# A change to a kernel

A Trainium2 kernel in raw Bass. Each change is traced through the code before it is run; then its result is given, and at the end why.

## The inputs

The reference program's inputs, by name, type and shape:

~~~text
x: float32 [2, 128, 256]
ctx_1024: float32 [2, 2048, 128]
mask_BxS2_bf1: bool [2, 2048]
L0_xattn_Wq: float32 [256, 2048]
L0_xattn_Wk: float32 [128, 1024]
L0_xattn_Wv: float32 [128, 1024]
L0_xattn_Wo: float32 [2048, 256]
L0_attn_W_in: float32 [256, 512]
L0_attn_conv_w: float32 [256, 256, 4]
L0_attn_conv_b: float32 [256]
L0_attn_W_x: float32 [256, 160]
L0_attn_W_dt: float32 [128, 256]
L0_attn_b_dt: float32 [256]
L0_attn_A_log: float32 [256, 16]
L0_attn_D: float32 [256]
L0_attn_W_out: float32 [256, 256]
L0_ffn_w1: float32 [1024, 256]
L0_ffn_w2: float32 [256, 1024]
L1_xattn_Wq: float32 [256, 256]
L1_xattn_bq: float32 [256]
L1_xattn_Wk: float32 [128, 256]
L1_xattn_bk: float32 [256]
L1_xattn_Wv: float32 [128, 256]
L1_xattn_bv: float32 [256]
L1_xattn_Wkv_dca: float32 [128, 512]
L1_xattn_bkv_dca: float32 [512]
L1_xattn_qn_w: float32 [16]
L1_xattn_qn_b: float32 [16]
L1_xattn_kn_w: float32 [16]
L1_xattn_kn_b: float32 [16]
L1_xattn_kn_dca_w: float32 [16]
L1_xattn_kn_dca_b: float32 [16]
L1_xattn_Wo: float32 [256, 256]
L1_xattn_bo: float32 [256]
L1_attn_qkv: float32 [256, 768]
L1_attn_o_proj: float32 [256, 256]
L1_attn_gamma: float32 [256]
L1_attn_beta: float32 [256]
L1_ffn_gate_W_packed: int32 [2048, 128]
L1_ffn_gate_scales: float32 [2048, 8]
L1_ffn_up_W_packed: int32 [2048, 128]
L1_ffn_up_scales: float32 [2048, 8]
L1_ffn_down_W_packed: int32 [256, 1024]
L1_ffn_down_scales: float32 [256, 64]
L2_xattn_Wq: float32 [256, 2048]
L2_xattn_Wk: float32 [128, 1024]
L2_xattn_Wv: float32 [128, 1024]
L2_xattn_Wo: float32 [2048, 256]
L2_attn_q_w: float32 [256, 256]
L2_attn_q_b: float32 [256]
L2_attn_k_w: float32 [256, 256]
L2_attn_k_b: float32 [256]
L2_attn_v_w: float32 [256, 256]
L2_attn_v_b: float32 [256]
L2_attn_o_w: float32 [256, 256]
L2_attn_o_b: float32 [256]
L2_attn_q_norm_gamma: float32 [16]
L2_attn_q_norm_beta: float32 [16]
L2_attn_k_norm_gamma: float32 [16]
L2_attn_k_norm_beta: float32 [16]
L2_ffn_norm_w: float32 [256]
L2_ffn_router_w: float32 [32, 256]
L2_ffn_w1: float32 [32, 256, 256]
L2_ffn_w2: float32 [32, 128, 256]
L2_ffn_sg: float32 [256, 256]
L2_ffn_su: float32 [256, 256]
L2_ffn_sd: float32 [256, 256]
L3_xattn_Wq: float32 [256, 2048]
L3_xattn_Wk: float32 [128, 1024]
L3_xattn_Wv: float32 [128, 1024]
L3_xattn_Wo: float32 [2048, 256]
L3_attn_in_proj_w: float32 [1288, 256]
L3_attn_out_proj_w: float32 [256, 512]
L3_attn_D: float32 [8]
L3_attn_dt_bias: float32 [8]
L3_attn_A_log: float32 [8]
L3_attn_bnorm_w: float32 [128]
L3_attn_cnorm_w: float32 [128]
L3_attn_ln_w: float32 [256]
L3_attn_ln_b: float32 [256]
L3_ffn_gate_w: float32 [8, 256]
L3_ffn_w13: float32 [8, 512, 256]
L3_ffn_w2: float32 [8, 256, 256]
L3_ffn_sw1: float32 [256, 256]
L3_ffn_sw2: float32 [256, 256]
L3_ffn_sw3: float32 [256, 256]
L3_ffn_expert_bias: float32 [8]
~~~

## The kernel

This version passes the check below. Parts that the changes do not touch are left out, as marked.

~~~python
from collections import namedtuple
from contextlib import ExitStack
import numpy as np
import concourse.bass as bass
from concourse import mybir
from concourse.alu_op_type import AluOpType as ALU
ACT = mybir.ActivationFunctionType
AX_X = mybir.AxisListType.X
F32 = mybir.dt.float32
BF16 = mybir.dt.bfloat16
F16 = mybir.dt.float16
I32 = mybir.dt.int32
U8 = mybir.dt.uint8
P = 128
B = 2
D = 256
DC = D // P
# ... lines 18 to 42 left out
def begin(nc, stack, dram):
# ... lines 44 to 58 left out
    k.hm = sb("hm", [P, 16])
# ... lines 60 to 68 left out
    k.ps = stack.enter_context(nc.psum_tensor("ps", [P, 8, 512], F32))
# ... lines 70 to 85 left out
        last = k.nc.vector.bn_stats(k.stats[:, b, :], x[:, b, :])
    chain(last)
    for b in range(B):
        last = k.nc.vector.bn_aggr(k.mv[:, b, :], k.stats[:, b, :])
# ... lines 90 to 98 left out
        last = nc.vector.tensor_scalar(out[:, b, :], x[:, b, :], k.mv[:, b, 0:1], k.rstd[:, 0, b:b + 1],
                                       ALU.subtract, ALU.mult)
# ... lines 101 to 126 left out
def keep_busy(k, bank, count, data=None):
# ... lines 128 to 130 left out
def xT_tensor(k, pe, src, bank, n, cols=None):
# ... lines 132 to 140 left out
def load(k, sp, slot, names):
    sem = (k.g.w_loaded0, k.g.w_loaded1)[slot]
    at = 0
    for name in names:
# ... lines 145 to 151 left out
        elif src.shape[0] == 8:
# ... lines 153 to 199 left out
def xattn_layer(k, name, slot, loaded, stage_loads):
    nc, g = k.nc, k.g
    n = k.ln
    ps = k.ps
# ... lines 204 to 208 left out
    with ExitStack() as stack:
        def sb(nm, shape, dt=F32):
            return stack.enter_context(nc.sbuf_tensor(f"{name}_{nm}", shape, dt))
        s = semaphores(nc, stack, name, "wq0 wq1 wv0 wv1 out_done qT_psum qT_ready qk_psum qk_high qk_ready s_ready "
# ... lines 213 to 257 left out
        with nc.Block() as block:
# ... lines 259 to 306 left out
            def _(pe):
# ... lines 308 to 313 left out
                def q_project(i, j, first):
                    if first and opening:
                        pe.wait_ge((g.first_w0, g.first_w1)[j], 16)
                    elif first:
# ... lines 318 to 327 left out
                def qk_project(i, j):
                    pe.wait_ge(s.qT_ready, 2 * i + j + 1)
# ... lines 330 to 442 left out
            def _(act):
# ... lines 444 to 446 left out
                def q_copy(i, j):
                    act.wait_ge(s.qT_psum, 2 * i + j + 1)
                    nc.scalar.copy(qT[:].rearrange("p h t -> p (h t)"), PREP).then_inc(s.qT_ready, 1)
# ... lines 450 to 554 left out
            def _(dve):
# ... lines 556 to 563 left out
                def any_key():
                    nc.vector.tensor_reduce(anyone[:], mask32, AX_X, ALU.max).then_inc(s.mask_ready, 1)
# ... lines 566 to 677 left out
def mamba_layer(k, name, slot, loaded, stage_loads):
    nc, g, ps, n = k.nc, k.g, k.ps, k.ln
# ... lines 680 to 685 left out
    with ExitStack() as stack:
# ... lines 687 to 715 left out
        with nc.Block() as block:
# ... lines 717 to 720 left out
            def _(pool):
# ... lines 722 to 728 left out
                nc.gpsimd.tensor_copy(sel, three[:].rearrange("p (n o) -> p n o", o=1)
                                      .broadcast_to([COPIES, 2 * MN, P])).then_inc(s.sel_ready, 1)
# ... lines 731 to 871 left out
            def _(dve):
# ... lines 873 to 901 left out
                def inputs(unit):
                    half, c = units[unit]
                    dve.wait_ge(s.b_psum, half + 1)
                    nc.vector.tensor_tensor(h[:, unit, :, :], z[:, c:c + 1, :].broadcast_to([P, NHALF, T]), low,
# ... lines 906 to 958 left out
def bit_layer(k, name, slot, loaded, stage_loads):
    nc, g, ps, n = k.nc, k.g, k.ps, k.ln
# ... lines 961 to 963 left out
    with ExitStack() as stack:
# ... lines 965 to 982 left out
        with nc.Block() as block:
# ... lines 984 to 1053 left out
            def _(dve):
# ... lines 1055 to 1061 left out
                def act_scale(j, b, src):
                    chain(nc.vector.tensor_reduce(am[:, j, b:b + 1], src, AX_X, ALU.max, apply_absolute_value=True))
# ... lines 1064 to 1087 left out
def causal_layer(k, name, slot, loaded, stage_loads):
    nc, g, ps, n = k.nc, k.g, k.ps, k.ln
    qkv, wo, gamma, beta = pieces(k, slot, (DC * 3 * D, DC * D, DC, DC))
    qkv, wo = c3(qkv, DC), c3(wo, DC)
    with ExitStack() as stack:
# ... lines 1093 to 1106 left out
        with nc.Block() as block:
# ... lines 1108 to 1184 left out
            def _(dve):
# ... lines 1186 to 1194 left out
                nc.vector.tensor_reduce(mx[:], p[:], AX_X, ALU.max, negate=True).then_inc(s.m_ready, 1)
# ... lines 1196 to 1211 left out
    nc, g, ps, n = k.nc, k.g, k.ps, k.ln
# ... lines 1213 to 1351 left out
NH, HW = 16, 16
H_EPS = 1e-6
HS = 0.25
def over_heads(v, heads=NH):
    return v.rearrange("p (a d) -> p a d", a=1).broadcast_to([P, heads, HW])
def per_head(v):
    return v.rearrange("p (h a) -> p h a", a=1).broadcast_to([v.shape[0], v.shape[1], HW])
def heads_layer(k, name, slot, loaded, stage_loads):
    nc, g, ps, n = k.nc, k.g, k.ps, k.ln
# ... lines 1361 to 1363 left out
    with ExitStack() as stack:
        def sb(nm, shape, dt=F32):
            return stack.enter_context(nc.sbuf_tensor(f"{name}_{nm}", shape, dt))
        s = semaphores(nc, stack, name, "q_psum v_psum v_ready h_ready sub_ready sq_ready var_ready std_ready qk_ready qkT_psum qT_ready "
# ... lines 1368 to 1381 left out
        with nc.Block() as block:
# ... lines 1383 to 1386 left out
            def _(pe):
# ... lines 1388 to 1413 left out
                def scores(u):
                    b, c, half = u // 4, u // 2 % 2, u % 2
                    pe.wait_ge(s.qT_ready, b + 1)
# ... lines 1417 to 1460 left out
            def _(act):
# ... lines 1462 to 1470 left out
                def queries(b):
                    act.wait_ge(s.qkT_psum, b + 1)
                    nc.scalar.activation(flat(qT[:, b, :, :]), ps[:, 4 + b, 0:DC * P], ACT.Identity,
                                         bias=cols[:, 2:3], scale=cols[:, 0:1]).then_inc(s.qT_ready, 1)
# ... lines 1475 to 1483 left out
                for u in range(GROUPS):
# ... lines 1485 to 1494 left out
                    elif u == 1:
                        keys(1, 2, 5)
                    elif u == 2:
# ... lines 1498 to 1501 left out
            def _(dve):
# ... lines 1503 to 1505 left out
                nc.vector.tensor_scalar(hs[:, 0, :], k.hm[:, 0:8], cols[:, 1:2], None, ALU.mult).then_inc(s.h_ready, 1)
                nc.vector.tensor_scalar(hs[:, 1, :], k.hm[:, 0:8], cols[:, 3:4], None, ALU.mult).then_inc(s.h_ready, 1)
                def both(b):
                    return qk[:, b, :, :, :].rearrange("p j h d -> p (j h) d")
                for b in range(B):
# ... lines 1511 to 1516 left out
                    chain(nc.vector.tensor_reduce(mean, both(b), AX_X, ALU.add))
                    chain(nc.vector.tensor_scalar(mean, mean, 1.0 / HW, None, ALU.mult))
                    nc.vector.tensor_tensor(both(b), both(b), per_head(mean), ALU.subtract).then_inc(s.sub_ready, 1)
                for b in range(B):
                    var = st[:, b, 1, :]
                    dve.wait_ge(s.sq_ready, b + 1)
                    chain(nc.vector.tensor_reduce(var, sq[:, b, :, :], AX_X, ALU.add))
                    nc.vector.tensor_scalar(var, var, 1.0 / HW, H_EPS, ALU.mult, ALU.add).then_inc(s.var_ready, 1)
                dve.wait_ge(s.sub_ready, B)
                for b in range(B):
                    var = st[:, b, 1, :]
                    dve.wait_ge(s.std_ready, b + 1)
                    chain(nc.vector.reciprocal(var, var))
                    nc.vector.tensor_tensor(both(b), both(b), per_head(var), ALU.mult).then_inc(s.qk_ready, 1)
# ... lines 1531 to 1537 left out
                def centre(u):
                    dve.wait_ge(s.s_psum, u + 1)
                    sc = c3(ps[:, 6 + u % 2, :], 4)
                    chain(nc.vector.tensor_reduce(mx[:, u, :], sc, AX_X, ALU.max))
                    if u >= 2:
                        dve.wait_ge(s.pT_psum, u - 1)
                    nc.vector.tensor_tensor(p[:, u % 2, :, :], sc,
                                            mx[:, u, :].rearrange("p (h a) -> p h a", a=1).broadcast_to([P, 4, P]),
                                            ALU.subtract).then_inc(s.p_cent, 1)
                centre(0)
                for u in range(GROUPS):
# ... lines 1549 to 1552 left out
                    chain(nc.vector.tensor_reduce(rs[:, u, :], p[:, u % 2, :, :], AX_X, ALU.add))
# ... lines 1554 to 1556 left out
                    nc.vector.tensor_tensor(o[:, b, h0:h0 + 4, :], c3(ps[:, 3, h0 * HW:(h0 + 4) * HW], 4),
                                            per_head(rs[:, u, :]), ALU.mult).then_inc(s.o_ready, 1)
# ... lines 1559 to 1568 left out
def moe_layer(k, name, slot, loaded, stage_loads):
    nc, g, ps, n = k.nc, k.g, k.ps, k.ln
# ... lines 1571 to 1573 left out
    with ExitStack() as stack:
# ... lines 1575 to 1606 left out
        with nc.Block() as block:
# ... lines 1608 to 1719 left out
            def _(dve):
# ... lines 1721 to 1748 left out
                chain(nc.vector.tensor_reduce(mx[:], lg, AX_X, ALU.max))
                nc.vector.tensor_tensor(sc[:], lg, mx[:].rearrange("p (b a) -> p b a", a=1).broadcast_to([P, B, ME]),
# ... lines 1751 to 1767 left out
                chain(nc.vector.tensor_reduce(mx[:], sc[:], AX_X, ALU.add))
# ... lines 1769 to 1773 left out
                def wide(v):
                    return v.rearrange("p (b a) -> p b a", a=1).broadcast_to(full)
# ... lines 1776 to 1778 left out
                kth = best[:, :, MTOP - 1:MTOP].broadcast_to(full)
# ... lines 1780 to 1787 left out
                chain(nc.vector.tensor_reduce(need[:], gt[:], AX_X, ALU.add))
# ... lines 1789 to 1793 left out
                chain(nc.vector.tensor_reduce(total[:], gt[:], AX_X, ALU.add))
# ... lines 1795 to 1811 left out
LAST = 16
# ... lines 1813 to 1824 left out
def fine_xattn_layer(k, name, slot, loaded, stage_loads):
    nc, g, ps, n = k.nc, k.g, k.ps, k.ln
# ... lines 1827 to 1834 left out
    with ExitStack() as stack:
        def sb(nm, shape, dt=F32):
            return stack.enter_context(nc.sbuf_tensor(f"{name}_{nm}", shape, dt))
        s = semaphores(nc, stack, name, "wc_ready b_split b_ready w_high w_low pool_done set "
                 "kv_psum sq_ready v_ready var_ready std_ready kn_ready k_high k_low turned0 turned1 q_turned "
                 "q_psum q_added q_centred q_squared qvar qstd qn_ready q1_ready q2_ready q_high q_stacked aux_ready qT_psum qT_ready "
                 "d_psum d_centred d_squared dvar dstd dn_ready dT_psum dT_ready dm_ready vrep_psum vb_ready ds_psum dcent dexp dp_ready "
# ... lines 1842 to 1861 left out
        qsq = late[:, 512:1024].rearrange("p (n d) -> p n d", d=HW)
        q2 = late[:, 1024:1536].rearrange("p (n d) -> p n d", d=HW)
        kvd = late[0:B * LAST, 1536:2048].rearrange("p (j h d) -> p j h d", j=2, h=NH)
        qstack = late[:, 2560:3584].bitcast(F16).rearrange("p (n a d) -> p n a d", a=4, d=HW)
        kdm = wkv.rearrange("p (a h y) -> p a h y", a=B * DC, h=8)
        dsq = wdca[0:B * LAST, 0:D].rearrange("p (h d) -> p h d", h=NH)
        vdb = flat(wq).rearrange("p (b c h d) -> p b c h d", b=B, c=DC, h=8)
        pd = flat(k.xn[:]).rearrange("p (n y) -> p n y", y=LAST)
# ... lines 1870 to 1872 left out
        qb = sb("qb", [P, B * NH])
        kst = sb("kst", [P, 2, FGR * NH])
        dst = sb("dst", [B * LAST, 2, NH])
        sel = sb("sel", [B * LAST, B, P])
        kdT = sb("kdT", [P, DC, B, LAST])
        dmx = sb("dmx", [P, 2 * NH])
        onesh = sb("onesh", [2, P], F16)
        eps = sb("eps", [P, 2])
        ctx_end = sb("ctx_end", [P, 2, B, LAST], F16)
        gone = sb("gone", [P, NH], F16)
        wm = sb("wm", [P, 2, NH])
        mx = sb("mx", [P, 2, 4, 4])
        mm = sb("mm", [P, 4])
        mh = sb("mh", [P, 8], F16)
        osb = sb("osb", [P, P])
        rr = sb("rr", [P, 4])
        part = sb("part", [P, 4, HW])
        oT = sb("oT", [P, DC, B, P])
        S_BANK = (4, 5, 6)
        ST_BANK = (0, 1, 2)
        O_BANK = (7, 3)
        turned = (s.turned0, s.turned1)
        def banks(gi):
            return ps[:, 2 * (gi % 2):2 * (gi % 2) + 2, :].rearrange("p t (h e) -> p t h e", h=NH)
        def half(which):
            return slice(64 * which, 64 * which + 64)
        with nc.Block() as block:
            @block.sync
            def _(sp):
                stage_loads(sp)
                for gi in range(GROUPS):
                    tile = FGR * gi
                    if gi == GROUPS * 3 // 4:
                        sp.wait_ge(s.q_turned, 16)
                        sp.wait_ge(s.qT_psum, 1)
                        sp.wait_ge(s.dT_psum, 1)
                        sp.wait_ge(s.vrep_psum, 1)
                    sp.wait_ge(s.k_low, gi + 1)
# ... lines 1911 to 1917 stand in the diff
                                               qstack.rearrange("p n a d -> p (n a d)")).then_inc(s.q_turned, 16)
            @block.gpsimd
            def _(pool):
                done = Chain(pool, s.pool_done, 0)
                nc.gpsimd.memset(onesh[:], 1.0).then_inc(s.set, 1)
                nc.gpsimd.tensor_copy(ctx_end[:], k.ctxT[:, :, :, CTX - LAST:])
                nc.gpsimd.memset(eps[:, 0:1], H_EPS * QUP * QUP)
                nc.gpsimd.memset(eps[:, 1:2], H_EPS).then_inc(s.set, 1)
                pool.wait_ge(s.b_ready, 1)
                done(nc.gpsimd.memset(kstack[:, :, :, :, 2, :].rearrange("p u t h d -> p (u t h) d"), 0.0))
                for j in range(4):
                    nc.gpsimd.memset(kstack[:, :, :, j::4, 2, j:8:4].rearrange("p u t h d -> p (u t) h d"), -M_UNIT)
                nc.gpsimd.memset(kstack[:, :, :, :, 2, 8:10].rearrange("p u t h d -> p (u t h) d"), 1.0)
                done(nc.gpsimd.memset(gone[:], 0.0))
                done(nc.gpsimd.affine_select(out=gone[:], in_=gone[:], compare_op=ALU.is_ge, fill=-AWAY, base=P - LAST - 1,
                                             pattern=[[0, NH]], channel_multiplier=-1))
                done(nc.gpsimd.memset(qstack[:, :, 2, :], 0.0))
                nc.gpsimd.memset(qstack[:, :, 2, 10:11], AWAY).then_inc(s.set, 1)
                for b in range(B):
                    last = nc.gpsimd.tensor_copy(sel[:, b, :].rearrange("p (h y) -> p h y", h=8),
                                                 k.ident[0:B * LAST, b * LAST:(b + 1) * LAST]
                                                 .rearrange("p (a y) -> p a y", a=1).broadcast_to([B * LAST, 8, LAST]))
                last.then_inc(s.set, 1)
                nc.gpsimd.memset(v_heads[:, :, :, HW:], 1.0)
                nc.gpsimd.memset(v[:, :, NH * (HW + 1):], 0.0)
                def row_of(w):
                    return w.rearrange("p (a n) -> p a n", a=1).broadcast_to([P, B, D])
                qr = q.rearrange("p b h d -> p b (h d)")
                for gi in range(GROUPS):
                    pool.wait_ge(s.k_high, gi + 1)
                    mine = kstack[:, gi % 2, :, :, :, :].rearrange("p t h a d -> p (t h) a d")
                    high = mine[:, :, 0, :]
                    if gi % (GROUPS // B) == GROUPS // B - 1:
                        nc.gpsimd.tensor_copy(kstack[:, 1, 1, :, 2, 10], gone[:])
                    if gi == GROUPS // B + 1:
                        nc.gpsimd.memset(kstack[:, 1, 1, :, 2, 10:11], 0.0)
# ... lines 1954 to 1974 stand in the diff
                return G, at, pair, which, S_BANK[task % 3]
            @block.tensor
            def _(pe):
                wait_weights(k, pe, slot, loaded)
                def products(gi):
                    if gi >= 2:
                        pe.wait_ge(s.kn_ready, gi - 1)
                        pe.wait_ge(s.v_ready, gi - 1)
                    for t in range(FGR):
                        tile = FGR * gi + t
                        for a, (cp, wpart) in enumerate(PARTS):
                            nc.tensor.matmul(ps[:, 2 * (gi % 2) + t, :],
                                             k.ctxT[:, cp, tile // KT, tile % KT * P:(tile % KT + 1) * P],
                                             wp[:, wpart, :], start=(a == 0), stop=False)
                def offsets(gi):
                    for t in range(FGR):
                        last = nc.tensor.matmul(ps[:, 2 * (gi % 2) + t, :], onesh[:], brow, start=False, stop=True)
                    last.then_inc(s.kv_psum, 1)
                def scores(first, end):
                    for task in range(first, end):
                        G, at, pair, which, bank = s_task(task)
                        b, a = G // 4, 2 * (G % 4) + pair
                        ahead = task + 1 if which == 0 and task + 1 < end else task
                        if ahead >= 3:
                            pe.wait_ge(s.s_read, ahead - 2)
                        nc.tensor.matmul(ps[:, bank, :], qs[half(which), b, a, :],
                                         ks[b][half(which), 4 * at:4 * at + 4, a, :],
                                         start=True, stop=True).then_inc(s.s_ready, 1)
                def maxima_turned(G):
                    pe.wait_ge(s.m_ready, G + 1)
                    if G >= 2:
                        pe.wait_ge(s.o_ready, G - 1)
                    if G == 1:
                        pe.wait_ge(s.do_ready, 1)
                    if G == 5:
                        pe.wait_ge(s.oT_ready, 1)
                    for j in (32, 96):
                        last = nc.tensor.matmul(ps[j:j + 8, O_BANK[G % 2], 0:P], mh[:], k.identh[:], start=True, stop=True)
# ... lines 2013 to 2022 left out
                    for i in range(4):
                        for which in range(2):
                            last = nc.tensor.matmul(ps[:, ST_BANK[(first + which) % 3], i * P:(i + 1) * P],
                                                    ks[b][half(which), 4 * at + i, a, :], qs[half(which), b, a, :],
                                                    start=True, stop=True)
                            if i == 3:
                                last.then_inc(s.st_ready, 1)
                def mix(step, part_):
                    G, at = step // 4, step % 4
                    pe.wait_ge(s.p_ready, 4 * step + 4)
                    for i in (2 * part_, 2 * part_ + 1):
                        for j in range(4):
                            h = 4 * (G % 4) + j
                            last = nc.tensor.matmul(ps[32 * j:32 * j + 32, O_BANK[G % 2], 0:P],
                                                    v[:, G // 4 * KT + 4 * at + i, h * (HW + 1):h * (HW + 1) + 32],
                                                    pt[step % 3][:, j, i, :], start=(at == 0 and i == 0),
                                                    stop=(at == 3 and i == 3), skip_group_check=True)
                    if part_:
                        last.then_inc(s.mixed, 1)
                def turn_mixed(G, bank):
                    pe.wait_ge(s.o_copied, G + 1)
                    nc.tensor.transpose(ps[:, bank, 0:P], osb[:], k.ident[:]).then_inc(s.o_psum, 1)
                def turn_out(G, b, cs, bank):
                    pe.wait_ge(s.o_ready, G + 1)
                    for c in cs:
                        last = nc.tensor.transpose(ps[:, bank, c * P:(c + 1) * P], o[:, b, c * P:(c + 1) * P], k.ident[:])
                    last.then_inc(s.oT_psum, 1)
                def project(b, c):
                    return nc.tensor.matmul(ps[:, 7, b * D:(b + 1) * D], oT[:, c, b, :], wo[:, c, :],
                                            start=(c == 0), stop=(c == DC - 1), skip_group_check=True)
                keep_busy(k, 7, 12)
                pe.wait_ge(s.w_low, 1)
                products(0)
                products(1)
                pe.wait_ge(s.b_ready, 1)
                pe.wait_ge(s.set, 1)
                offsets(0)
                offsets(1)
                keep_busy(k, 7, 5)
                for gi in range(GROUPS):
                    if gi == EARLY:
                        pe.wait_ge(s.q_turned, 16)
                        for p in range(2):
                            pe.wait_ge(turned[p], 16 * GROUPS // 4)
                    if gi >= EARLY:
# ... lines 2068 to 2074 stand in the diff
                                last = nc.tensor.matmul(ps[:, 7, b * D:(b + 1) * D], k.xnT[:, c, b * P:(b + 1) * P],
                                                        wq[:, c, :], start=(c == 0), stop=(c == DC - 1))
                        last.then_inc(s.q_psum, 1)
                    if gi + 2 < GROUPS:
                        products(gi + 2)
                        offsets(gi + 2)
                    if gi == 0:
                        xT_tensor(k, pe, k.xn, 4, n)
                    if gi == 2:
                        pe.wait_ge(s.w_low, 2)
                        pe.wait_ge(s.set, 2)
                        for a, (cp, wpart) in enumerate(PARTS):
# ... lines 2087 to 2093 stand in the diff
                                                       kvd[:, 0, 8 * c:8 * c + 8, :].rearrange("p h d -> p (h d)"),
                                                       k.ident[0:B * LAST, 0:B * LAST])
                        last.then_inc(s.dT_psum, 1)
                        pe.wait_ge(s.set, 4)
                        for b in range(B):
# ... lines 2099 to 2105 stand in the diff
                                last = nc.tensor.transpose(ps[:, 4, c * T + b * P:c * T + (b + 1) * P],
# ... lines 2107 to 2113 stand in the diff
                        for b in range(B):
                            for c in range(DC):
                                at = DC * b + c
                                last = nc.tensor.matmul(ps[:, 7, at * P:(at + 1) * P], qT[:, c, b * P:(b + 1) * P],
                                                        kdm[:, at, :, :].rearrange("p h y -> p (h y)"), start=True, stop=True)
                        last.then_inc(s.ds_psum, 1)
                def turn_last():
                    pe.wait_ge(s.dp_ready, 1)
                    for at in range(B * DC):
                        last = nc.tensor.transpose(ps[:, 3, at * P:(at + 1) * P],
                                                   pd[:, 8 * at:8 * at + 8, :].rearrange("p h y -> p (h y)"), k.ident[:])
                    last.then_inc(s.dpT_psum, 1)
                def mix_last():
                    pe.wait_ge(s.dpT_ready, 1)
                    for b in range(B):
                        for c in range(DC):
                            last = nc.tensor.matmul(ps[:, 3, b * D + c * P:b * D + (c + 1) * P], pdT[:, b, c, :],
                                                    vdb[:, b, c, :, :].rearrange("p h d -> p (h d)"), start=True, stop=True)
                    last.then_inc(s.do_psum, 1)
                scores(15, 18)
                pe.wait_ge(s.dcent, 1)
                maxima_turned(0)
                scores(18, 20)
                for p in range(2):
                    pe.wait_ge(turned[p], 16 * GROUPS // 2)
                pe.wait_ge(s.kn_ready, GROUPS)
                pe.wait_ge(s.v_ready, GROUPS)
                for step in range(STEPS):
                    G, at = step // 4, step % 4
                    if step + AHEAD < STEPS:
                        scores(4 * (step + AHEAD), 4 * (step + AHEAD) + 2)
                    if step == 1:
                        turn_last()
                    if step == 2:
                        mix_last()
                    if at == 1 and G >= 1:
                        turn_mixed(G - 1, O_BANK[(G + 1) % 2])
                    if at == 2 and G == 4:
# ... lines 2152 to 2162 left out
                    if at == 2 and G == SETS - 1:
                        turn_out(5, 1, (0,), 4)
                    if at == 3 and G == SETS - 1:
                        pe.wait_ge(s.o_ready, SETS - 1)
                        pe.wait_ge(s.oT_ready, 2)
                        project(0, 0)
                        project(0, 1)
                        project(1, 0).then_inc(s.out_psum, 1)
                mix(STEPS - 1, 0)
                mix(STEPS - 1, 1)
                turn_mixed(SETS - 1, 5)
                turn_out(SETS - 1, 1, (1,), 6)
                pe.wait_ge(s.oT_ready, 3)
                project(1, 1).then_inc(s.out_psum, 1)
            @block.scalar
            def _(act):
                wait_weights(k, act, slot, loaded)
                act.wait_ge(s.set, 2)
                def keys_high(gi):
                    act.wait_ge(s.kn_ready, gi + 1)
                    if gi >= 2:
                        act.wait_ge(turned[gi % 2], 16 * (gi // 2))
                    nc.scalar.copy(kstack[:, gi % 2, :, :, 0, :], knf[:, gi % 2, :, :, :]).then_inc(s.k_high, 1)
                for gi in range(GROUPS):
                    act.wait_ge(s.kv_psum, gi + 1)
                    if gi >= 2:
                        act.wait_ge(s.var_ready, gi - 1)
                    nc.scalar.activation(sqt[:, gi % 2, :, :, :], banks(gi)[:, :, :, 0:HW], ACT.Square,
                                         bias=k.zero[:]).then_inc(s.sq_ready, 1)
                    nc.scalar.mul(v_heads[:, FGR * gi:FGR * gi + FGR, :, 0:HW], banks(gi)[:, :, :, HW:], 1.0 / QUP)\
                        .then_inc(s.v_ready, 1)
                    act.wait_ge(s.var_ready, gi + 1)
                    nc.scalar.activation(kst[:, gi % 2, :], kst[:, gi % 2, :], ACT.Sqrt, bias=eps[:, 0:1],
                                         scale=1.0 / HW)\
                        .then_inc(s.std_ready, 1)
                    if gi == 0:
                        ln_scalar(k, act, n)
                    else:
# ... lines 2201 to 2230 stand in the diff
                keys_high(GROUPS - 1)
                act.wait_ge(s.dcent, 1)
                nc.scalar.activation(pd, pd, ACT.Exp, bias=k.zero[:], scale=HS).then_inc(s.dexp, 1)
                def last_turned():
                    act.wait_ge(s.dpT_psum, 1)
                    nc.scalar.copy(pdT.rearrange("p b c q -> p (b c q)"), ps[:, 3, :]).then_inc(s.dpT_ready, 1)
                def last_mixed():
                    act.wait_ge(s.do_psum, 1)
                    nc.scalar.copy(flat(o[:]), ps[:, 3, :]).then_inc(s.do_ready, 1)
                def set_maxima(G):
                    b, a = G // 4, 2 * (G % 4)
                    act.wait_ge(s.m_psum, G + 1)
                    for j in (32, 96):
                        nc.scalar.copy(qs[j:j + 8, b, a:a + 2, :],
                                       ps[j:j + 8, O_BANK[G % 2], 0:P].rearrange("p (a q) -> p a q", a=1)
                                       .broadcast_to([8, 2, P])).then_inc(s.m_set, 1)
                def probs(step, j):
                    piece = 4 * step + j
                    act.wait_ge(s.st_ready, piece + 1)
                    nc.scalar.activation(pt[step % 3][:, j, :, :].rearrange("p i q -> p (i q)"), ps[:, ST_BANK[piece % 3], :],
                                         ACT.Exp, bias=k.zero[:], scale=HS).then_inc(s.p_ready, 1)
                def copy_out(which, b, cs, bank):
                    act.wait_ge(s.oT_psum, which + 1)
                    for c in cs:
                        last = nc.scalar.copy(oT[:, c, b, :], ps[:, bank, c * P:(c + 1) * P])
                    last.then_inc(s.oT_ready, 1)
                def copy_mixed(G):
                    act.wait_ge(s.mixed, 4 * G + 4)
                    if G:
                        act.wait_ge(s.o_psum, G)
                    nc.scalar.copy(osb[:], ps[:, O_BANK[G % 2], 0:P]).then_inc(s.o_copied, 1)
                set_maxima(0)
                act.wait_ge(s.k_low, GROUPS)
                for p in range(2):
                    act.wait_ge(turned[p], 16 * GROUPS // 2)
                for step in range(STEPS):
                    G, at = step // 4, step % 4
                    if step >= 3:
# ... lines 2269 to 2286 left out
            def _(dve):
                wait_weights(k, dve, slot, loaded)
                chain = Chain(dve, g.dve_chain, k.dve_n)
                def centre(j, w):
                    chain(nc.vector.tensor_reduce(wm[:, j, :], w[:, :, 0:HW], AX_X, ALU.add))
                    chain(nc.vector.tensor_scalar(wm[:, j, :], wm[:, j, :], 1.0 / HW, None, ALU.mult))
                    nc.vector.tensor_tensor(w[:, :, 0:HW], w[:, :, 0:HW], per_head(wm[:, j, :]), ALU.subtract)\
                        .then_inc(s.wc_ready, 1)
                    dve.wait_ge(s.wc_ready, j + 1)
                centre(0, wkv_h)
                nc.vector.tensor_scalar(wp[:, 0, :], wkv, QUP, None, ALU.mult).then_inc(s.w_high, 1)
                dve.wait_ge(s.w_high, 1)
                nc.vector.scalar_tensor_tensor(wp[:, 1, :], wkv, QUP, wp[:, 0, :], ALU.mult, ALU.subtract)\
                    .then_inc(s.w_low, 1)
                centre(1, bkv_h)
                nc.vector.tensor_scalar(bhigh, bkv[0:2, :], QUP, None, ALU.mult).then_inc(s.b_split, 1)
                dve.wait_ge(s.b_split, 1)
                nc.vector.tensor_scalar(bmask, bhigh, k.ident[0:2, 1:2], None, ALU.mult).then_inc(s.b_split, 1)
                dve.wait_ge(s.b_split, 2)
                nc.vector.scalar_tensor_tensor(brow, bkv[0:2, :], QUP, bmask, ALU.mult, ALU.subtract)\
                    .then_inc(s.b_ready, 1)
                def variance(gi):
                    dve.wait_ge(s.sq_ready, gi + 1)
                    nc.vector.tensor_reduce(kst[:, gi % 2, :], sqt[:, gi % 2, :, :, :]
                                            .rearrange("p t h d -> p (t h) d"), AX_X, ALU.add).then_inc(s.var_ready, 1)
                def scale(gi):
                    dve.wait_ge(s.std_ready, gi + 1)
                    chain(nc.vector.reciprocal(kst[:, gi % 2, :], kst[:, gi % 2, :]))
                    if gi >= 2:
                        dve.wait_ge(s.k_low, gi - 1)
                    for t in range(FGR):
                        last = nc.vector.tensor_tensor(knf[:, gi % 2, t, :, :], banks(gi)[:, t, :, 0:HW],
                                                       per_head(kst[:, gi % 2, t * NH:(t + 1) * NH]), ALU.mult)
                    last.then_inc(s.kn_ready, 1)
                qf = q.rearrange("p b h d -> p (b h) d")
                mean, var = qst[:, 0, :], qst[:, 1, :]
                kd = kvd[:, 0, :, :]
                def beside(gi):
                    if gi == 0:
                        k.dve_n = chain.n
                        ln_vector(k, dve, k.x, k.xn, LN_EPS, n)
                        chain.n = k.dve_n
                    elif gi == 1:
                        nc.vector.tensor_scalar(wdp[:, 0, :], wdca, QUP, None, ALU.mult).then_inc(s.w_high, 1)
# ... lines 2331 to 2337 stand in the diff
                                                      bq.rearrange("p (a n) -> p a n", a=1).broadcast_to([P, B, D]), ALU.add))
# ... lines 2339 to 2364 stand in the diff
                        nc.vector.tensor_copy(qstack[:, :, 2, 8], qb[:]).then_inc(s.aux_ready, 1)
# ... lines 2366 to 2372 stand in the diff
                                at = b * D + c * P
                                last = nc.vector.tensor_tensor(vdb[:, b, c, :, :],
# ... lines 2375 to 2389 stand in the diff
                        nc.vector.tensor_tensor(pd, sc, per_head(dmx[:]), ALU.subtract).then_inc(s.dcent, 1)
                def last_weights():
                    dve.wait_ge(s.dexp, 1)
                    chain(nc.vector.tensor_reduce(dmx[:], pd, AX_X, ALU.add))
                    chain(nc.vector.reciprocal(dmx[:], dmx[:]))
                    nc.vector.tensor_tensor(pd, pd, per_head(dmx[:]), ALU.mult).then_inc(s.dp_ready, 1)
                def maxima(first, end):
                    for task in range(first, end):
                        G, at, pair, which, bank = s_task(task)
                        dve.wait_ge(s.s_ready, task + 1)
                        nc.vector.tensor_reduce(mx[:, G % 2, 2 * pair + which, at:at + 1], ps[:, bank, :], AX_X, ALU.max)\
                            .then_inc(s.s_read, 1)
                def maximum(G):
                    dve.wait_ge(s.s_read, 16 * G + 16)
                    chain(nc.vector.tensor_reduce(mm[:], mx[:, G % 2, :, :], AX_X, ALU.max))
                    if G:
                        dve.wait_ge(s.m_psum, G)
                    chain(nc.vector.tensor_scalar(mh[:, 0:4], mm[:], 1.0 / M_UNIT, None, ALU.mult))
                    nc.vector.scalar_tensor_tensor(mh[:, 4:8], mm[:], 1.0 / M_UNIT, mh[:, 0:4], ALU.mult, ALU.subtract)\
                        .then_inc(s.m_ready, 1)
                def gather(G, bank):
                    b, h = G // 4, 4 * (G % 4)
                    turned_ = ps[:, bank, 0:P].rearrange("p (j e) -> p j e", j=4)
                    dve.wait_ge(s.o_psum, G + 1)
                    chain(nc.vector.reciprocal(rr[:], turned_[:, :, HW]))
                    chain(nc.vector.tensor_tensor(part[:], turned_[:, :, 0:HW], per_head(rr[:]), ALU.mult))
                    mine = o[:, b, h * HW:(h + 4) * HW]
                    nc.vector.tensor_tensor(mine, part[:].rearrange("p j d -> p (j d)"), mine, ALU.add)\
                        .then_inc(s.o_ready, 1)
                for gi in range(GROUPS):
                    variance(gi)
                    if gi >= 2:
                        beside(gi)
                    scale(gi)
                    if gi < 2:
                        beside(gi)
                    if gi >= EARLY:
                        maxima(3 * (gi - EARLY), 3 * (gi - EARLY) + 3)
# ... lines 2428 to 2452 left out
def ssd_layer(k, name, slot, loaded, stage_loads):
    nc, g, ps, n = k.nc, k.g, k.ps, k.ln
# ... lines 2455 to 2458 left out
    with ExitStack() as stack:
# ... lines 2460 to 2489 left out
        with nc.Block() as block:
# ... lines 2491 to 2611 left out
            def _(dve):
# ... lines 2613 to 2635 left out
                for b in range(B):
                    nc.vector.tensor_copy(dAw[:, b, :, :], dA[:, b, :].rearrange("p (h a) -> p h a", a=1)
                                          .broadcast_to([P, SH, P])).then_inc(s.dAw_ready, 1)
# ... lines 2639 to 2664 left out
                for b in range(B):
                    dve.wait_ge(s.l_exp, b + 1)
                    nc.vector.tensor_tensor(lm[:, b, :, :], lm[:, b, :, :],
                                            gm[:, b:b + 1, :].broadcast_to([P, SH, P]), ALU.mult).then_inc(s.m_ready, 1)
# ... lines 2669 to 2692 left out
def each_block(v):
    return v.rearrange("p (n a) -> p n a", a=1).broadcast_to([P, v.shape[1], BLK])
# ... lines 2695 to 2708 left out
def bits_of(k, j, shape):
    return k.bits[:, j:j + 1].rearrange("p (a n) -> p a n", a=1).broadcast_to(shape)
def expert_exponents(k, dve, w, e):
# ... lines 2712 to 2714 left out
    nc.vector.tensor_reduce(ex, raw_expert(k, e).rearrange("p (n k) -> p n k", k=BLK), AX_X, ALU.max,
# ... lines 2716 to 2737 left out
        last = nc.vector.tensor_tensor(y[j], y[j], r[j], ALU.subtract)
# ... lines 2739 to 2782 left out
def fp8_layer(k, name, slot, loaded, stage_loads):
    nc, g, ps, n = k.nc, k.g, k.ps, k.ln
# ... lines 2785 to 2787 left out
    with ExitStack() as stack:
# ... lines 2789 to 2825 left out
        with nc.Block() as block:
# ... lines 2827 to 2830 left out
            def _(pe):
# ... lines 2832 to 2847 left out
                def spread(i, q):
# ... lines 2849 to 2852 left out
                    elif i >= 3:
                        pe.wait_ge(s.pieces_act, i - 2)
                    elif i == 1:
# ... lines 2856 to 2955 left out
            def _(dve):
# ... lines 2957 to 2962 left out
                def each(v):
                    return v.rearrange("p b (n a) -> p b n a", a=1).broadcast_to([P, B, NB, BLK])
                def wide(v, shape):
                    return v.rearrange("p (b a) -> p b a", a=1).broadcast_to(shape)
# ... lines 2967 to 2978 left out
                nc.vector.tensor_reduce(xmax[:], blocks(k.xn[:]), AX_X, ALU.max, apply_absolute_value=True)
                dve.wait_ge(s.l_sig, 1)
                full = [P, B, FE]
                chain(nc.vector.tensor_tensor(choice[:], sc[:], ebias.rearrange("p (a e) -> p a e", a=1)
                                              .broadcast_to(full), ALU.add))
# ... lines 2984 to 2986 left out
                kth = best[:, :, FTOP - 1:FTOP].broadcast_to(full)
# ... lines 2988 to 2991 left out
                chain(nc.vector.tensor_reduce(need[:], gt[:], AX_X, ALU.add))
# ... lines 2993 to 3002 left out
                chain(nc.vector.tensor_reduce(w[:], ms[:], AX_X, ALU.add))
# ... lines 3004 to 3006 left out
                chain(nc.vector.tensor_tensor(w[:], w[:], tot[:].rearrange("p (a b) -> p a b", a=1)
                                              .broadcast_to([P, 2, B]), ALU.mult))
# ... lines 3009 to 3021 left out
                def quantise_h(j):
# ... lines 3023 to 3026 left out
                    chain(nc.vector.tensor_reduce(ex[:, j, :, :], blocks(h[:]), AX_X, ALU.max, apply_absolute_value=True))
# ... lines 3028 to 3086 left out
def constants_pool(k, pool):
# ... lines 3088 to 3099 left out
    nc.gpsimd.affine_select(out=k.hm[:], in_=k.ones[:, 0:16], compare_op=ALU.is_ge, fill=0.0, base=0,
                            pattern=[[0, 2], [-16, 8]], channel_multiplier=1).then_inc(g.const_id, 1)
    pool.wait_ge(g.const_id, 2)
    nc.gpsimd.affine_select(out=k.hm[:], in_=k.hm[:], compare_op=ALU.is_ge, fill=0.0, base=15,
# ... lines 3104 to 3178 left out
    both = [np.concatenate([rows(w1[e]), w2[e]], axis=1) for e in range(ME)]
# ... lines 3180 to 3215 left out
~~~

## The check

Each version is built for the chip and then run in the instruction-level simulator with its race detector on. The run must end, and the outputs must be finite and agree with the reference within bounds. A version can fail by a data race, a semaphore race, a deadlock, NaN or inf, wrong values, a read of memory that it has not written, or a refusal by the build. The simulator fills memory that was never written with NaN and refuses most reads of bytes that still belong to an earlier tile. The race detector takes semaphore waits and drains, with what follows from them, as order. Queue order serves between TensorE's matmuls and transposes, except in the row-tile case below; on another engine it does not order a compute instruction's write after an earlier compute instruction's read, whatever the distance. It also counts as data races, when nothing orders them, two engines on one PSUM bank and 32-partition quadrant, reads included; two matmuls from different row tiles of one tiling mode into one bank and quadrant; and two Pool instructions in which different Q7 cores both read or both write the same 16 partitions, the cores being counted from each operand's start partition. A wait on an engine's compute instruction covers its earlier compute instructions. Most reads of SBUF or PSUM bytes last written under another tensor's name are refused, padding included.

## Change 1, to the kernel above

~~~diff
--- before.py
+++ after.py
@@ -1911,7 +1911,7 @@
                     sp.dma_start_transpose(
                         ks[tile // KT][:, tile % KT:tile % KT + FGR, :, :].rearrange("p t a y -> p (t a) y"),
                         kstack[:, gi % 2, :, :, :, :].rearrange("p t h a d -> p (t h a d)")).then_inc(turned[gi % 2], 16)
-                    if gi == 7:
+                    if gi == 8:
                         sp.wait_ge(s.q_stacked, 1)
                         sp.wait_ge(s.aux_ready, 2)
                         sp.dma_start_transpose(qs.rearrange("p b a q -> p (b a) q"),
@@ -1954,21 +1954,29 @@
                     nc.gpsimd.tensor_copy(mine[:, :, 3, :], high)
                     nc.gpsimd.tensor_tensor(mine[:, :, 1, :], knf[:, gi % 2, :, :, :].rearrange("p t h d -> p (t h) d"),
                                             high, ALU.subtract).then_inc(s.k_low, 1)
-                    if gi == 4:
+                    if gi == 5:
                         pool.wait_ge(s.qn_ready, 1)
                         done(nc.gpsimd.tensor_tensor(qr, qr, row_of(qnw), ALU.mult))
                         nc.gpsimd.tensor_tensor(qr, qr, row_of(qnb), ALU.add).then_inc(s.q1_ready, 1)
-                    if gi == 5:
+                    if gi == 6:
                         pool.wait_ge(s.q1_ready, 1)
                         nc.gpsimd.tensor_tensor(q2.rearrange("p (b h) d -> p b (h d)", b=B), qr, row_of(knw), ALU.mult)\
                             .then_inc(s.q2_ready, 1)
                         nc.gpsimd.tensor_tensor(qsq.rearrange("p (b h) d -> p b (h d)", b=B), qr, row_of(knb), ALU.mult)\
                             .then_inc(s.q2_ready, 1)
-                    if gi == 6:
+                    if gi == 7:
                         pool.wait_ge(s.q_high, 1)
                         nc.gpsimd.tensor_copy(qstack[:, :, 1, :], qstack[:, :, 0, :])
                         nc.gpsimd.tensor_tensor(qstack[:, :, 3, :], q2, qstack[:, :, 0, :], ALU.subtract)\
                             .then_inc(s.q_stacked, 1)
+                    if gi == 9:
+                        pool.wait_ge(s.dT_ready, 1)
+                        for b in range(B):
+                            for c in range(DC):
+                                last = nc.gpsimd.tensor_tensor(kdm[:, DC * b + c, :, :],
+                                                               kdT[:, c, b:b + 1, :].broadcast_to([P, 8, LAST]),
+                                                               per_head(k.hm[:, 0:8]), ALU.mult)
+                        last.then_inc(s.dm_ready, 1)
             def s_task(task):
                 quarter, pair, which = task // 4, task // 2 % 2, task % 2
                 G, at = quarter // 4, quarter % 4
@@ -2068,7 +2076,7 @@
                         scores(3 * (gi - EARLY), 3 * (gi - EARLY) + 3)
                     else:
                         keep_busy(k, 6, 3)
-                    if gi == 1:
+                    if gi == 2:
                         pe.wait_ge(g.xnT_ready, k.xt + 1)
                         for b in range(B):
                             for c in range(DC):
@@ -2087,7 +2095,7 @@
                             last = nc.tensor.matmul(ps[0:B * LAST, 5, :], ctx_end[:, cp, :, :].rearrange("p b y -> p (b y)"),
                                                     wdp[:, wpart, :], start=(a == 0), stop=(a == len(PARTS) - 1))
                         last.then_inc(s.d_psum, 1)
-                    if gi == 6:
+                    if gi == 8:
                         pe.wait_ge(s.dn_ready, 1)
                         for c in range(DC):
                             last = nc.tensor.transpose(ps[:, 5, c * B * LAST:(c + 1) * B * LAST],
@@ -2099,7 +2107,7 @@
                             last = nc.tensor.matmul(ps[:, 7, b * D:(b + 1) * D], sel[:, b, :],
                                                     kvd[:, 1, :, :].rearrange("p h d -> p (h d)"), start=True, stop=True)
                         last.then_inc(s.vrep_psum, 1)
-                    if gi == 7:
+                    if gi == 9:
                         pe.wait_ge(s.q1_ready, 1)
                         for c in range(DC):
                             for b in range(B):
@@ -2107,7 +2115,7 @@
                                                            q[:, b, 8 * c:8 * c + 8, :].rearrange("p h d -> p (h d)"),
                                                            k.ident[:])
                         last.then_inc(s.qT_psum, 1)
-                    if gi == 9:
+                    if gi == 11:
                         pe.wait_ge(s.dm_ready, 1)
                         pe.wait_ge(s.qT_ready, 1)
                         pe.wait_ge(s.vb_ready, 1)
@@ -2201,30 +2209,30 @@
                         keys_high(gi - 1)
                     if gi == 1:
                         xT_scalar(k, act, k.xnT, 4)
-                    if gi == 2:
+                    if gi == 4:
                         act.wait_ge(s.q_centred, 1)
                         nc.scalar.activation(qsq, q.rearrange("p b h d -> p (b h) d"), ACT.Square, bias=k.zero[:])\
                             .then_inc(s.q_squared, 1)
-                    if gi == 3:
+                    if gi == 5:
                         act.wait_ge(s.qvar, 1)
                         nc.scalar.activation(qst[:, 1, :], qst[:, 1, :], ACT.Sqrt, bias=eps[:, 1:2], scale=1.0 / HW)\
                             .then_inc(s.qstd, 1)
                         act.wait_ge(s.d_centred, 1)
                         nc.scalar.activation(dsq, kvd[:, 0, :, :], ACT.Square, bias=k.zero[0:B * LAST, :])\
                             .then_inc(s.d_squared, 1)
-                    if gi == 4:
+                    if gi == 6:
                         act.wait_ge(s.dvar, 1)
                         nc.scalar.activation(dst[:, 1, :], dst[:, 1, :], ACT.Sqrt, bias=eps[0:B * LAST, 1:2], scale=1.0 / HW)\
                             .then_inc(s.dstd, 1)
-                    if gi == 6:
+                    if gi == 8:
                         act.wait_ge(s.q2_ready, 1)
                         act.wait_ge(s.set, 3)
                         nc.scalar.copy(qstack[:, :, 0, :], q2).then_inc(s.q_high, 1)
-                    if gi == 7:
+                    if gi == 9:
                         act.wait_ge(s.dT_psum, 1)
                         nc.scalar.activation(kdT[:].rearrange("p c b y -> p (c b y)"), ps[:, 5, 0:B * DC * LAST], ACT.Identity,
                                              bias=cols[:, 1:2], scale=cols[:, 0:1]).then_inc(s.dT_ready, 1)
-                    if gi == 8:
+                    if gi == 10:
                         act.wait_ge(s.qT_psum, 1)
                         act.wait_ge(s.b_ready, 1)
                         nc.scalar.copy(flat(qT), ps[:, 4, :]).then_inc(s.qT_ready, 1)
@@ -2331,7 +2339,7 @@
                         dve.wait_ge(s.w_high, 2)
                         nc.vector.scalar_tensor_tensor(wdp[:, 1, :], wdca, QUP, wdp[:, 0, :], ALU.mult, ALU.subtract)\
                             .then_inc(s.w_low, 1)
-                    elif gi == 2:
+                    elif gi == 3:
                         dve.wait_ge(s.q_psum, 1)
                         chain(nc.vector.tensor_tensor(q.rearrange("p b h d -> p b (h d)"),
                                                       ps[:, 7, :].rearrange("p (b n) -> p b n", b=B),
@@ -2339,26 +2347,27 @@
                         chain(nc.vector.tensor_reduce(mean, qf, AX_X, ALU.add))
                         chain(nc.vector.tensor_scalar(mean, mean, 1.0 / HW, None, ALU.mult))
                         nc.vector.tensor_tensor(qf, qf, per_head(mean), ALU.subtract).then_inc(s.q_centred, 1)
-                    elif gi == 3:
-                        dve.wait_ge(s.q_squared, 1)
-                        nc.vector.tensor_reduce(var, qsq, AX_X, ALU.add).then_inc(s.qvar, 1)
+                    elif gi == 4:
                         dve.wait_ge(s.d_psum, 1)
                         chain(nc.vector.scalar_tensor_tensor(kvd.rearrange("p j h d -> p (j h d)"), ps[0:B * LAST, 5, :],
                                                              1.0 / QUP, bdca[0:B * LAST, :], ALU.mult, ALU.add))
                         chain(nc.vector.tensor_reduce(dst[:, 0, :], kd, AX_X, ALU.add))
                         chain(nc.vector.tensor_scalar(dst[:, 0, :], dst[:, 0, :], 1.0 / HW, None, ALU.mult))
                         nc.vector.tensor_tensor(kd, kd, per_head(dst[:, 0, :]), ALU.subtract).then_inc(s.d_centred, 1)
-                    elif gi == 4:
+                    elif gi == 5:
+                        dve.wait_ge(s.q_squared, 1)
+                        nc.vector.tensor_reduce(var, qsq, AX_X, ALU.add).then_inc(s.qvar, 1)
+                    elif gi == 6:
                         dve.wait_ge(s.qstd, 1)
                         chain(nc.vector.reciprocal(var, var))
                         nc.vector.tensor_tensor(qf, qf, per_head(var), ALU.mult).then_inc(s.qn_ready, 1)
                         dve.wait_ge(s.d_squared, 1)
                         nc.vector.tensor_reduce(dst[:, 1, :], dsq, AX_X, ALU.add).then_inc(s.dvar, 1)
-                    elif gi == 5:
+                    elif gi == 7:
                         dve.wait_ge(s.dstd, 1)
                         chain(nc.vector.reciprocal(dst[:, 1, :], dst[:, 1, :]))
                         nc.vector.tensor_tensor(kd, kd, per_head(dst[:, 1, :]), ALU.mult).then_inc(s.dn_ready, 1)
-                    elif gi == 6:
+                    elif gi == 8:
                         dve.wait_ge(s.q2_ready, 2)
                         chain(nc.vector.tensor_reduce(qb[:], qsq, AX_X, ALU.add))
                         dve.wait_ge(s.set, 3)
@@ -2366,7 +2375,7 @@
                         dve.wait_ge(s.aux_ready, 1)
                         nc.vector.tensor_tensor(qstack[:, :, 2, 9], qb[:], qstack[:, :, 2, 8], ALU.subtract)\
                             .then_inc(s.aux_ready, 1)
-                    elif gi == 7:
+                    elif gi == 10:
                         dve.wait_ge(s.vrep_psum, 1)
                         for b in range(B):
                             for c in range(DC):
@@ -2375,15 +2384,7 @@
                                                                ps[:, 7, at:at + P].rearrange("p (h d) -> p h d", h=8),
                                                                per_head(k.hm[:, 0:8]), ALU.mult)
                         last.then_inc(s.vb_ready, 1)
-                    elif gi == 8:
-                        dve.wait_ge(s.dT_ready, 1)
-                        for b in range(B):
-                            for c in range(DC):
-                                last = nc.vector.tensor_tensor(kdm[:, DC * b + c, :, :],
-                                                               kdT[:, c, b:b + 1, :].broadcast_to([P, 8, LAST]),
-                                                               per_head(k.hm[:, 0:8]), ALU.mult)
-                        last.then_inc(s.dm_ready, 1)
-                    elif gi == 10:
+                    elif gi == 13:
                         dve.wait_ge(s.ds_psum, 1)
                         sc = ps[:, 7, :].rearrange("p (n y) -> p n y", y=LAST)
                         chain(nc.vector.tensor_reduce(dmx[:], sc, AX_X, ALU.max))
~~~

### Trace

1. The hunks in order.
- SP: the qstack→qs transpose (q_turned) moves from gi 7 to 8.
- Pool: the q1, q2 and q_stacked blocks move from gi 4/5/6 to 5/6/7. A new gi 9 block builds kdm from kdT and k.hm and raises dm_ready.
- PE: the query projection (bank 7, q_psum) moves from gi 1 to 2. The dT transposes (bank 5) and vrep (bank 7) move from 6 to 8. The qT transposes (bank 4, qT_psum) move from 7 to 9. The ds matmuls (bank 7) move from 9 to 11.
- ACT: q_squared goes 2→4, qstd with d_squared 3→5, dstd 4→6, q_high 6→8, the kdT copy (bank 5) 7→9, and the qT copy (bank 4) 8→10.
- DVE: q centring goes 2→3, d centring 3→4, qvar to 5, qn and dvar to 6, dn to 7, qb to 8, vb 7→10, dcent 10→13. The kdm block is removed.

2. Constants. `v[:, G // 4 * KT + 4 * at + i, ...]` with at and i below 4 gives KT=16, so there are 32 tiles. `banks` takes two banks per group, so FGR=2 and GROUPS=16. The loop issues scores(3*(gi-EARLY), +3) and is followed by `scores(15, 18)`. Contiguous tasks need 3*(16-EARLY)=15, so EARLY=11. As a cross-check, `turned[p]` ≥ 16*16//4 = 64 means four groups of each parity, groups 0 to 7, which is all of batch 0.

3. Is there a wait cycle in the query chain?
- PE gi 2 raises q_psum before products(4). DVE beside(3) takes it.
- ACT gi 4 waits q_centred. DVE beside(5) waits q_squared. ACT gi 5 waits qvar after its own std_ready 6, and beside(5) comes before scale(5), so nothing is circular.
- DVE beside(6) waits qstd and d_squared from ACT gi 5. Pool gi 5 waits qn_ready after k_low 6. DVE scale(6) needs only k_low 5, and beside(6) is in front of it. This closes.
- Pool gi 6 raises q2_ready. ACT gi 8 waits for it and raises q_high. Pool gi 7 waits q_high after k_low 8. ACT gi 8 before that needs kv_psum 9, var_ready 9, kn_ready 8 and turned[1] ≥ 48, which is group 5. None of these comes from Pool after gi 7. This closes.
- SP gi 8 waits q_stacked and aux_ready 2. The latter comes from DVE beside(8), which needs q2_ready 2 and set 3. This closes.

4. Is there a wait cycle in the d chain and the tail?
- PE gi 8 waits dn_ready from beside(7), which needs dstd of ACT gi 6. ACT gi 9 waits dT_psum. Pool gi 9 waits dT_ready after k_low 10; k_high 10 is raised in ACT gi 10, later than ACT gi 9's block.
- ACT gi 10 waits qT_psum, raised in PE gi 9 after products(11) (kn_ready 10, needing k_low 8).
- PE gi 11 waits dm_ready (Pool gi 9), qT_ready (ACT gi 10) and vb_ready (DVE beside(10)). DVE beside(13) waits ds_psum. SP gi 12 waits q_turned, qT_psum, dT_psum and vrep_psum, all from gi 8 and 9. No deadlock appears.

5. The new Pool block: kdm, kdT and k.hm are SBUF, so no PSUM operand reaches Pool. The operands have shape [P, 8, 16], with broadcasts only on inputs. kdm lies on wkv, last read by DVE for w_low and the centring before b_ready, and Pool has waited `pool.wait_ge(s.b_ready, 1)`. kdT is written by ACT and covered by `pool.wait_ge(s.dT_ready, 1)`. The reader, PE, waits dm_ready. Legal and ordered in the printed lines. The declaration of wkv is left out.

6. Bank 7: q is written in PE gi 2 and read in DVE beside(3). vrep is written in gi 8, after PE has waited kn_ready 8. vrep is read in beside(10), and PE gi 11 waits vb_ready before ds. ds is read in beside(13), and `pe.wait_ge(s.dcent, 1)` stands before maxima_turned(0). Closed.

7. Bank 5: d is written in PE gi 2 and read in beside(4), which comes before kn_ready 5. dT is written in gi 8 and read by ACT in gi 9. Task 1 of scores writes bank 5 in gi 11. In gi 10, products(12) waits `s.kn_ready, gi - 1` with gi=12, that is kn_ready ≥ 11. That comes from scale(10), which waits std_ready 11, raised by ACT in its gi 10, after its gi 9 block. A wait on a compute instruction covers earlier compute instructions of its engine, so ACT's bank 5 read is ordered.

8. Bank 4: qT is now written in PE gi 9 and read by ACT in gi 10 with `nc.scalar.copy(flat(qT), ps[:, 4, :]).then_inc(s.qT_ready, 1)`. Task 0 has `S_BANK[0]` = 4 and is issued in PE gi 11 by scores(0, 3). Does anything order that write after the copy?
- ACT gi 10 runs: Square (sq_ready 11), mul (v_ready 11), Sqrt (std_ready 11), keys_high(9) (k_high 10), then the qT copy (qT_ready 1). The copy stands after all of these.
- PE's last waits before task 0 are products(12) in gi 10, with kn_ready 11 and v_ready 11. Both stem from ACT instructions in front of the copy.
- At gi == EARLY PE adds q_turned 16 and turned[p] 64. q_turned is issued by SP in gi 8 and rests on q_stacked and aux_ready 2, hence on ACT gi 8 and k_low 9 (ACT keys_high(8), in gi 9). turned 64 rests on groups 0 to 7.
- Inside scores(0, 3), task 0 has ahead = 1, so `if ahead >= 3` adds no wait.
- `pe.wait_ge(s.qT_ready, 1)` stands in the gi 11 ds block, which follows scores(0, 3) and products(13) in the queue.
So nothing orders task 0's matmul after the copy.

9. The passing placement for comparison: the copy stood in ACT gi 8, and kn_ready 11 (through std_ready 11 of ACT gi 10) covered it. The shift by two moved the copy behind the last increment that PE observes before gi 11. PE writes bank 4 over all 128 partitions and ACT reads the same bytes. The Trainium skill's PSUM page also makes two engines on one bank and quadrant a collision unless a semaphore separates them.

10. Does timing matter? In practice DVE's scale(10) and products(12) may take longer than ACT's two copies, so values may come out right. The race detector takes only waits as order, so the pair is unordered on every schedule that reaches gi 11.

11. Other places, briefly. vdb is written over wq in beside(10), after q_psum. dsq over wdca is written in ACT gi 5, after d_centred, which follows the gi 1 reads of wdca on DVE. qsq and q2 are read before aux_ready and q_stacked, so before q_turned, which SP waits at gi 12. No second fault is visible. The addresses of ks, qT and q are left out.

12. Weighing: the wait chains end, the new Pool instructions are legal, and banks 5 and 7 are ordered. Bank 4 is not: PE task 0 in gi 11 against the ACT qT copy of gi 10. The forecast is a data race on PSUM bank 4, before any wrong value is seen.

Verdict before the run: it fails with a data race (chance of passing: 6 in 100).

### Result

The version failed with a data race.

~~~text
PsumBankConflict: PSUM bank conflict (core 0): Activation READ(ps) and the earlier PE WRITE(ps) both use PSUM bank 4, partitions 0-31, and nothing orders them: the earlier instruction is PE instruction #1960 and engine Activation is only synchronized with PE instructions through #1948.
Prior Instruction I-3639 :  PE Matmult wait:S[L1_xattn_turned1]>=64 out=[dt.float32@ps_set+2048:[[4096, 128], [1, 512]]] in=[dt.float16@arena0_set+11520:[[27904, 64], [1024, 4], [1, 128]], dt.float16@arena0_set+4608:[[27904, 64], [1, 128]]] start_tensor_calc=True stop_tensor_calc=True tile_size=(64, 128) tile_position=(0, 0)  update:S[L1_xattn_s_ready]++1
Current Instruction I-5342 : ACT TensorCopy wait:S[L1_xattn_b_ready]>=1 out=[dt.float32@arena0_set+4864:[[13952, 128], [1, 512]]] in=[dt.float32@ps_set+2048:[[4096, 128], [1, 512]]]  update:S[L1_xattn_qT_ready]++1
~~~

## Trying a fix

Step 8 found it: PE #1960 is task 0 in bank 4, I-5342 the `qT` copy; the copy's engine is synchronized with PE only through #1948. PE's existing `qT_ready` wait follows `scores(0, 3)`. A repair must put one before task 0 at `EARLY`, keeping the new schedule.

~~~diff
--- before.py
+++ after.py
@@ -2071,4 +2071,5 @@
                     if gi == EARLY:
                         pe.wait_ge(s.q_turned, 16)
+                        pe.wait_ge(s.qT_ready, 1)
                         for p in range(2):
                             pe.wait_ge(turned[p], 16 * GROUPS // 4)
~~~

The copy raises `qT_ready` itself, so task 0 now follows its read of bank 4. The new wait closes no cycle: ACT's group 10 needs `qT_psum` from PE group 9, `kv_psum` 11 from group 8 and earlier transposes, nothing from PE group 11. No count changes. The remaining risk is an overlay in the left-out addresses, since `kdm` and `qT` are now read in group 11; the printed offsets make that unlikely. Chance of passing: 85 in 100.

The patched version passed the check.

The patched version passed, so the new wait adds no deadlock; it was not run on a chip. The patch cures the fault and keeps every move of the change. PE's `scores(0, 3)` and what queues behind it now wait for the `qT` copy, and the later `qT_ready` wait in group 11 is now redundant. The forecast's "the printed offsets make that unlikely" rests in part on left-out lines: `kdm` lies on `wkv`, whose address is not printed.

## Why change 1 failed

The deciding rule stands in the message and in the Trainium skill's PSUM page: two engines on one PSUM bank and quadrant need an order between them. Before the change the copy was protected more than once. It stood in group 8, ahead of `std_ready` 11, and PE waited for `qT_ready` itself in the ds block of group 9, before `scores(0, 3)`. A chip would be harmed if the two met, by a collision with wrong reads, or if task 0 went first, by scores copied into `qT`.

The trace in hindsight. The forecast was right, and step 8 decided it. Step 9 gives only one of the protections that the change removed: it misses that PE's own wait on `qT_ready` stood in group 9, ahead of task 0, and moved behind it with the ds block. Step 7's closing of bank 5 holds by the printed waits.

Step 10 is false where it says that "the race detector takes only waits as order": drains and TensorE queue order count too. Neither joins ACT to PE here, so its conclusion that the pair is unordered stands.

EARLY = 11 and GROUPS = 16 in step 2 were derived, since their definitions are left out. Steps 5 and 11 admit unseen addresses. The trace named no second fault, and the patched version's pass shows none to the checker.

To carry over. When a PSUM evacuation is moved to a later trip of a software pipeline, find the bank's next writer and check that a wait in front of its write still rests, directly or through other engines, on an increment that a compute instruction or an explicit drain of the reading engine makes at or after the moved read, not merely in the same trip.
